# A change to a kernel

A Trainium2 kernel in raw Bass. Each change is traced through the code before it is run; then its result is given, and at the end why.

## The inputs

From the reference program:

~~~python
kernel_name = 'mk_gnn_ffn_d4_gnn_r32_3b1894'
~~~

The reference program's inputs, by name, type and shape:

~~~text
x: float32 [256, 768]
src: int32 [8192]
dst: int32 [8192]
edge_type_34: int32 [8192]
L0_gnn_W1: float32 [768, 6144]
L0_gnn_a_src1: float32 [8, 768]
L0_gnn_a_dst1: float32 [8, 768]
L0_gnn_b1: float32 [6144]
L0_gnn_W2: float32 [6144, 768]
L0_gnn_a_src2: float32 [1, 768]
L0_gnn_a_dst2: float32 [1, 768]
L0_gnn_b2: float32 [768]
L0_ffn_fc1_w: float32 [96, 768]
L0_ffn_fc1_b: float32 [96]
L0_ffn_fc2_w: float32 [768, 96]
L0_ffn_fc2_b: float32 [768]
L0_ffn_gate_pair: float32 [6, 2, 768]
L0_ffn_atom_in_w: float32 [5, 96, 768]
L0_ffn_atom_in_b: float32 [5, 96]
L0_ffn_atom_out_w: float32 [5, 768, 96]
L0_ffn_atom_out_b: float32 [5, 768]
L0_ffn_balance_bias: float32 [6, 2]
L1_gnn_W1: float32 [768, 6144]
L1_gnn_a_src1: float32 [8, 768]
L1_gnn_a_dst1: float32 [8, 768]
L1_gnn_b1: float32 [6144]
L1_gnn_W2: float32 [6144, 768]
L1_gnn_a_src2: float32 [1, 768]
L1_gnn_a_dst2: float32 [1, 768]
L1_gnn_b2: float32 [768]
L1_ffn_W1: float32 [512, 768]
L1_ffn_b1: float32 [512]
L1_ffn_W2: float32 [768, 512]
L1_ffn_b2: float32 [768]
L1_ffn_Wo: float32 [768, 768]
L1_ffn_bo: float32 [768]
L1_ffn_gamma: float32 [768]
L1_ffn_beta: float32 [768]
L2_gnn_W: float32 [768, 768]
L2_gnn_b: float32 [768]
L2_ffn_router_w: float32 [768, 8]
L2_ffn_router_b: float32 [8]
L2_ffn_w1: float32 [8, 768, 64]
L2_ffn_w2: float32 [8, 768, 64]
L2_ffn_w3: float32 [8, 64, 768]
L3_gnn_W_rel: float32 [34, 768, 768]
L3_gnn_W_root: float32 [768, 768]
L3_gnn_b_rgcn: float32 [768]
L3_gnn_W_gcn: float32 [768, 768]
L3_gnn_b_gcn: float32 [768]
L3_ffn_Wr: float32 [768, 8]
L3_ffn_br: float32 [8]
L3_ffn_W1: float32 [8, 768, 96]
L3_ffn_b1: float32 [8, 96]
L3_ffn_W2: float32 [8, 96, 768]
L3_ffn_b2: float32 [8, 768]
L3_ffn_ln_g: float32 [768]
L3_ffn_ln_b: float32 [768]
~~~

## The kernel

This version passes the check below. Parts that the changes do not touch are left out, as marked.

~~~python
from contextlib import ExitStack, contextmanager
import numpy as np
import concourse.bass as bass
from concourse import mybir
FP32 = mybir.dt.float32
BF16 = mybir.dt.bfloat16
FP32R = mybir.dt.float32r
INT32 = mybir.dt.int32
UINT32 = mybir.dt.uint32
ALU = mybir.AluOpType
ACT = mybir.ActivationFunctionType
AX = mybir.AxisListType
P = 128
N = 256
M = N // P
D = 768
# ... lines 17 to 20 left out
HEADS = 8
REL = 34
HALF = D // 2
NONE = -1.0e30
LN_EPS = 1e-5
DUMP = REL * N
ROWS = DUMP + 2 * N
NCLS, ATOMS, FH = 6, 5, 96
# ... lines 29 to 31 left out
class Steps:
    def __init__(self, eng, sem):
        self.eng, self.sem, self.base, self.n = eng, sem, 0, 0
    def __call__(self, ins):
        ins.then_inc(self.sem, 1)
        self.n += 1
        self.eng.wait_ge(self.sem, self.base + self.n)
    @contextmanager
    def loop(self, first, last, each):
        before = self.n
        with self.eng.Fori(first, last) as i:
            self.base, self.n = (i - first) * each + before, 0
            yield i
            assert self.n == each, self.n
        self.base, self.n = 0, before + (last - first) * each
def gnn_ffn_kernel(nc, t):
    ctx = ExitStack()
    with ctx:
        def sb(name, shape, dt=FP32):
            return ctx.enter_context(nc.sbuf_tensor(name, shape, dt))
        def sem(name):
            return ctx.enter_context(nc.semaphore(name))
# ... lines 54 to 56 left out
        x_sb = sb("x_sb", [P, M, D])
# ... lines 58 to 64 left out
        h_sb = z_b[:, :, :].rearrange("p (m a) n -> p m (a n)", m=M)
        neg_b = sb("neg_b", [P, K, N])
        xn = neg_b[:, :, :].rearrange("p (m a) n -> p m (a n)", m=M)
# ... lines 68 to 72 left out
        gamma_bc, beta_bc = a_bc[:, 0, :], a_bc[:, 1, :]
        bias_bc = sb("bias_bc", [P, D])
        hbias_bc = sb("hbias_bc", [P, D])
        b1c = sb("b1c", [P, 2, HEADS * K])
# ... lines 77 to 108 left out
        aT_hi = sb("aT_hi", [P, M, N], FP32R)
        aT_lo = sb("aT_lo", [P, M, N], FP32R)
        small = sb("small", [P, 8])
        stats = sb("stats", [P, M, 2, 6])
        mv = sb("mv", [P, M, 2])
        std = sb("std", [P, M])
        rstd = sb("rstd", [P, M])
        gp = h_sb[0:NCLS, :, :]
        bb = sb("bb", [NCLS, 2])
        gate = sb("gate", [NCLS, 40])
        wdiag = sb("wdiag", [NCLS, 2, NCLS])
# ... lines 120 to 125 left out
        lg = sb("lg", [P, 16, M, 8])
        outb = spare[:, 0:D].bitcast(BF16).rearrange("p (m n) -> p m n", m=M)
# ... lines 128 to 133 left out
        bank = [ctx.enter_context(nc.psum_tensor(f"bank{i}", [P, 512], FP32)) for i in range(8)]
        table = nc.dram_tensor("table", (ROWS, N), FP32, kind="Internal").ap()
        w_full = [sem("w_full_0"), sem("w_full_1")]
        w_high = [sem("w_high_0"), sem("w_high_1")]
        w_low = [sem("w_low_0"), sem("w_low_1")]
        w_used = sem("w_used")
        ld_x, ld_edge, ld_const = sem("ld_x"), sem("ld_edge"), sem("ld_const")
        ld_a, ld_bias = sem("ld_a"), sem("ld_bias")
        ld_mid, ld_gate = sem("ld_mid"), sem("ld_gate")
        ld_ct = [sem("ld_ct0"), sem("ld_ct1")]
        zeroed, cleared = sem("zeroed"), sem("cleared")
        dve_step, pool_step, act_step = sem("dve_step"), sem("pool_step"), sem("act_step")
        consts = sem("consts")
        e_hot, e_used, e_cnt, e_mask = sem("e_hot"), sem("e_used"), sem("e_cnt"), sem("e_mask")
        b_hot, b_key, b_same, b_tri, b_first, b_rows, b_kept = [sem("b_" + s) for s in ("hot", "key", "same", "tri", "first", "rows", "kept")]
        b_taken, b_turn, e_added = sem("b_taken"), sem("b_turn"), sem("e_added")
        e_cntT, e_deg, e_std, e_dinv = sem("e_cntT"), sem("e_deg"), sem("e_std"), sem("e_dinv")
        e_cntT_high, e_cntT_low = sem("e_cntT_high"), sem("e_cntT_low")
        seeded = sem("seeded")
        ln_var, ln_std, ln_xn, ln_t, ln_high, ln_low = [sem("ln_" + s) for s in ("var", "std", "xn", "t", "high", "low")]
        h_mm, h_kept, h_high, h_low = sem("h_mm"), sem("h_kept"), sem("h_high"), sem("h_low")
        scored, src_row, masked, exped, normed = [sem(s) for s in ("scored", "src_row", "masked", "exped", "normed")]
# ... lines 156 to 162 stand in the diff
        g_mm, g_kept, g_high, g_low, g_out = [sem("gcn_" + s) for s in ("mm", "kept", "high", "low", "out")]
        rw_high, rw_low = sem("rw_high"), sem("rw_low")
        r_norm, r_t, r_thigh, r_tlow, r_mm, r_high, r_low = [sem("rel_" + s) for s in ("norm", "t", "thigh", "tlow", "mm", "high", "low")]
        x_high, x_low = sem("x_high"), sem("x_low")
        stored = sem("stored")
        C_GAT, C_FFN0, C_FFN1, C_GCN2, C_FFN2, C_ROOT, C_REL, C_GCN3, C_FFN3 = (0, 20), 18, 38, 41, 42, 45, 46, 80, 81
        def nth(c):
            return c - 1 if c < C_GAT[1] else c - 3
        NTH_GAT = (0, 18)
# ... lines 172 to 174 left out
        WHOLE = (P, (3, 3), D)
        def used(c):
            return c + 3
        NCONST = 7
        LD_MID = {1: 16 * 3, 2: 16 * 6, 3: 16 * 11}
        def row_tiles(dram, n):
# ... lines 181 to 187 stand in the diff
        ZT = [flat(ap[0:FH + 1, 2:6, :])[:, 0:ATOMS * P] for ap in (hid_hi, hid_lo)]
        REL_A = [alpha, prob]
# ... lines 190 to 192 left out
        def _(sp):
            sp.dma_start(x_sb[:, :, :], row_tiles(t["x"], P)).then_inc(ld_x, 16)
            for j, name in enumerate(("src", "dst", "edge_type_34")):
                sp.dma_start(edge_i[:, j, :], t[name]).then_inc(ld_edge, 16)
            def load(n, dram, shape=WHOLE):
                rows_, tiles, cols = shape
                for p in range(2):
                    sp.wait_ge(w_high[p], n)
                    sp.wait_ge(w_low[p], n)
                    sp.dma_start(w_in[0:rows_, p, 0:tiles[p], 0:cols],
                                 row_tiles(dram, rows_)[:, p * tiles[0]:p * tiles[0] + tiles[p], :]).then_inc(w_full[p], 16)
            def load_chunk(c, dram):
                load(nth(c), dram, SHAPES.get(c, WHOLE))
            def gat(layer):
                w1, w2, n0 = t[f"L{layer}_gnn_W1"], t[f"L{layer}_gnn_W2"], NTH_GAT[layer]
                load(n0 + 1, w1[:, 0:D])
                if layer == 0:
                    sp.wait_ge(zeroed, 1)
# ... lines 211 to 228 left out
            with sp.Fori(0, REL) as r:
                load(r + nth(C_REL), t["L3_gnn_W_rel"][bass.ds(r * D, D), :])
            load_chunk(C_GCN3, t["L3_gnn_W_gcn"])
# ... lines 232 to 240 stand in the diff
            pool.memset(zrow[:, :], 0.0).then_inc(zeroed, 1)
            pool.memset(ones[:, :], 1.0).then_inc(consts, 1)
            pool.memset(zero[:, :], 0.0).then_inc(consts, 1)
            pool.memset(hat[:, :], 1.0).then_inc(w_used, 2)
# ... lines 245 to 260 left out
            def low(n, half, shape=WHOLE):
                rows_, tiles, cols = shape
                pool.wait_ge(w_high[1], n + 1)
                pool.tensor_tensor(w_lo[0:rows_, half, 3:3 + tiles[1], 0:cols], w_in[0:rows_, 1, 0:tiles[1], 0:cols],
                                   w_hi[0:rows_, half, 3:3 + tiles[1], 0:cols].bitcast(FP32), ALU.subtract).then_inc(w_low[1], 1)
# ... lines 266 to 275 left out
            def add(b, g):
# ... lines 277 to 279 left out
                pool.indirect_dma_start(
                    out=table, out_offset=bass.IndirectOffsetOnAxis(ap=row_i[:, g:g + 1], axis=0),
                    in_=rows[:, g, :], in_offset=None, compute_op=ALU.add).then_inc(e_added, 16)
# ... lines 283 to 286 left out
            def gat(layer):
                n0, b0 = NTH_GAT[layer], layer * HEADS
                def head(h):
                    low(h * 2 + (n0 + 2), 0)
                    batch(h + (b0 - 1))
                    low(h * 2 + (n0 + 3), 1)
# ... lines 293 to 303 left out
            pool.indirect_dma_start(
                out=table, out_offset=bass.IndirectOffsetOnAxis(ap=dump_i[:, :], axis=0),
                in_=zrow[:, :], in_offset=None, compute_op=ALU.add).then_inc(e_added, 16)
# ... lines 307 to 319 left out
        def _(pe):
# ... lines 321 to 335 left out
            def seed(banks):
                for b in banks:
# ... lines 338 to 350 stand in the diff
                for k in range(n):
                    last = mm3([(bank[b][:, c0:c1], rhs(k, o, o + c1 - c0)) for (b, c0, c1, o) in banks[m]],
                               lhs[k], k == 0, k == n - 1)
                return last
            def add(m, lhs, rhs, end=False):
# ... lines 356 to 392 left out
            def gat(layer):
                c0, n0, b0 = C_GAT[layer], NTH_GAT[layer], layer * HEADS
                def up(h, n, first=False):
                    weights(n)
                    for m, banks in ((0, (5, 6)), (1, (3, 4))):
                        if not first:
                            pe.wait_ge(z_kept, (h + HEADS * layer) * 3 + (-2 if m == 0 else 0))
# ... lines 400 to 407 left out
                        last.then_inc(*((h_mm, 1) if m == 0 else (w_used, 2 if first else 1)))
                def down(h, n, i0, i1, last_head=False):
                    for i in range(i0, i1):
                        m, k = i // K, i % K
                        if m == 0 and k % 2 == 0:
                            pe.wait_ge(hid_low, (h + HEADS * layer) * 3 + (k // 2 + 1))
# ... lines 414 to 418 left out
                    if i1 == M * K:
                        last.then_inc(w_used, 2 if last_head else 1)
# ... lines 421 to 452 left out
                pe.wait_ge(b_kept, 2 * HEADS + 2 * b0)
# ... lines 454 to 456 left out
                for m in range(M):
                    nodes(m, NODE_BANKS, [part(aT_hi, aT_lo, slice(0, P), sm, slice(m * P, (m + 1) * P)) for sm in range(M)],
                          of_h).then_inc(att2_mm, 1)
# ... lines 460 to 476 left out
            last.then_inc(f_mm[0], 1)
# ... lines 478 to 481 left out
            last.then_inc(w_used, 1)
            pe.wait_ge(f_dve[0], 3)
            mm(bank[5][0:FH + 1, 0:2 * NCLS], ones[0:NCLS, 0:FH + 1], flat(wdiag[:, :, :])).then_inc(f_mm[0], 1)
            pe.wait_ge(f_dve[0], 7)
            chunk(C_FFN0 + 1)
            hid0 = [part(hid_hi, hid_lo, slice(0, FH + 1), 0, slice(m * P, (m + 1) * P)) for m in range(M)]
            nodes(0, NODE_BANKS, [hid0[0]] + [(ZT[0][:, d * P:(d + 1) * P], ZT[1][:, d * P:(d + 1) * P]) for d in range(ATOMS)],
                  of_w(1, FH + 1)).then_inc(f_mm[0], 1)
            nodes(1, NODE_BANKS, [hid0[1]], of_w(1, FH + 1)).then_inc(w_used, 1)
# ... lines 491 to 506 left out
            pe.wait_ge(f_dve[1], 2)
            chunk(C_FFN1 + 1)
            columns(K, 1, hid_hi, hid_lo, INNER // P, 5, (f_mm[1], f_mm[1], w_used))
            pe.wait_ge(f_dve[1], 5)
            chunk(C_FFN1 + 2)
            nodes(0, NODE_BANKS, node_tile(xT_hi, xT_lo, 0, K), of_w(0)).then_inc(f_mm[1], 1)
            nodes(1, NODE_BANKS, node_tile(xT_hi, xT_lo, 1, K), of_w(0)).then_inc(w_used, 1)
            def gcn(s, half, c):
                chunk(c)
                nodes(0, NODE_BANKS, node_tile(xT_hi, xT_lo, 0, K), of_w(half)).then_inc(g_mm, 1)
                nodes(1, NODE_BANKS, node_tile(xT_hi, xT_lo, 1, K), of_w(half)).then_inc(w_used, 1)
# ... lines 518 to 522 left out
            def router(s):
# ... lines 524 to 528 left out
                last.then_inc(f_mm[s], 1)
# ... lines 530 to 533 left out
            for half, banks in ((0, (3, 4)), (1, (5, 7))):
# ... lines 535 to 539 left out
                last.then_inc(w_used, 1)
            pe.wait_ge(f_dve[2], 2)
            for j in range(2):
# ... lines 543 to 546 left out
                last.then_inc(f_mm[2], 1)
            pe.wait_ge(f_dve[2], 4)
            chunk(C_FFN2 + 2)
            nodes(0, NODE_BANKS, node_tile(hid_hi, hid_lo, 0, INNER // P), of_w(0)).then_inc(f_mm[2], 1)
            nodes(1, NODE_BANKS, node_tile(hid_hi, hid_lo, 1, INNER // P), of_w(0)).then_inc(w_used, 1)
# ... lines 552 to 555 left out
            add(1, node_tile(xT_hi, xT_lo, 1, K), of_w(1)).then_inc(w_used, 1)
# ... lines 557 to 570 left out
            def relation(r, half, ahead=True, end=False):
# ... lines 572 to 578 left out
                add(1, node_tile(*REL_T[half], 1, K), of_w(half), end).then_inc(w_used, 1)
# ... lines 580 to 588 left out
            gcn(1, 0, C_GCN3)
            transposed(8)
# ... lines 591 to 596 stand in the diff
                for e in (2 * j, 2 * j + 1):
                    for m in range(M):
                        last = pe.transpose(bank[3 + j][0:HID3 + 1, (e % 2) * N + m * P:(e % 2) * N + (m + 1) * P],
                                            ge[:, m, e, :], ident[:, :])
                last.then_inc(f_mm[3], 1)
            pe.wait_ge(f_dve[3], 7)
            chunk(C_FFN3 + 1)
            chunk(C_FFN3 + 2)
            for m in range(M):
                last = nodes(m, NODE_BANKS, [[ap[:, (e % 2) * N + m * P:(e % 2) * N + (m + 1) * P] for ap in HT3[e // 2]] for e in range(EXP3)],
                             lambda e, a, b: of_w(e // K, HID3 + 1)(e if e < K else (e - K) * 3, a, b))
# ... lines 608 to 613 stand in the diff
            act.dma_start(sbias[0:FH, 0:ATOMS + 1], t["ffn0_bias"]).then_inc(ld_const, 16)
            act.dma_start(sbias[:, 6:10], t["L1_ffn_b1"]).then_inc(ld_const, 16)
            act.dma_start(sbias[:, 10:16], t["L1_ffn_b2"]).then_inc(ld_const, 16)
            def row_bc(out, dram, mark):
                act.dma_start(out, dram.partition_broadcast(P)).then_inc(mark, 16)
# ... lines 619 to 624 left out
            def keep(out, ps, mark, func=ACT.Copy, **kw):
                act.activation(out, ps, func, **kw).then_inc(mark, 1)
            def high(n, free, half, shape=WHOLE):
                rows_, tiles, cols = shape
                act.wait_ge(w_used, free)
                for p in range(2):
                    act.wait_ge(w_full[p], n * 16)
# ... lines 632 to 642 stand in the diff
                    keep(flat(xT_hi[:, 2 * j:2 * j + 2, :]), bank[3 + j][:, :], ln_high)
            def attend(u, ahead):
# ... lines 645 to 650 left out
            def gat(layer, after):
                c0, n0, b0 = C_GAT[layer], NTH_GAT[layer], layer * HEADS
# ... lines 653 to 657 left out
                def head(h, ahead, first_head=False, last_head=False):
                    u = h + 9 * layer
                    for m, banks in ((0, (5, 6)), (1, (3, 4))):
                        if m == 0:
                            act.wait_ge(h_mm, h + (HEADS * layer + 1))
                        else:
                            act.wait_ge(w_used, h * 2 + used(c0))
                        for out, mark in ((h_sb, h_kept), (h_hi, h_high)):
                            for j in range(2):
                                keep(out[:, m, j * HALF:(j + 1) * HALF], bank[banks[j]][:, 0:HALF], mark)
                        if m == 0 and not first_head:
                            for j in range(2):
                                batch_rows(h + (b0 - 1), j)
                    if not last_head:
                        high(h * 2 + (n0 + 2), h * 2 + (c0 + 3), 0)
                    attend(u, ahead)
                    n2 = n0 + 2 * HEADS if last_head else h * 2 + (n0 + 3)
                    if last_head:
                        high(n2, h * 2 + (c0 + 4), 1)
                    a = (h + HEADS * layer) * 3
                    for j, b in enumerate((5, 3, 4)):
                        act.wait_ge(att_mm, a + (j + 1))
                        for k in (2 * j, 2 * j + 1):
                            last = act.activation(z_b[:, k, :], bank[b][:, (k % 2) * N:(k % 2 + 1) * N], ACT.Identity,
                                                  bias=b1_head[:, k:k + 1])
                        last.then_inc(z_kept, 1)
                    for j in range(3):
                        act.wait_ge(z_neg, a + (j + 1))
                        keep(neg_b[:, 2 * j:2 * j + 2, :], neg_b[:, 2 * j:2 * j + 2, :], z_exp, ACT.Exp)
                    if not last_head:
                        high(n2, h * 2 + (c0 + 4), 1)
                    for j in range(3):
                        act.wait_ge(elu, a + (j + 1))
                        keep(hid_hi[:, 2 * j:2 * j + 2, :], neg_b[:, 2 * j:2 * j + 2, :], hid_high)
# ... lines 692 to 697 left out
                act.wait_ge(w_used, used(c0 + 17))
                for m in range(M):
                    for out, mark in ((h_sb, h_kept), (h_hi, h_high)):
                        for (b, c0_, c1, o) in SUM_BANKS[m]:
                            keep(out[:, m, o:o + c1 - c0_], bank[b][:, c0_:c1], mark)
# ... lines 703 to 716 stand in the diff
            keep(gate[:, 8:11], gate[:, 0:3], f_act[0], ACT.Sqrt)
            act.wait_ge(f_dve[0], 2)
            keep(gate[:, 24:26], gate[:, 22:24], f_act[0], ACT.Exp)
            act.wait_ge(f_mm[0], 1)
            keep(hrow[0:FH, :], bank[3][0:FH, 0:N], f_act[0], ACT.Gelu, bias=sbias[0:FH, 0:1])
            act.wait_ge(w_used, used(C_FFN0))
            for a in range(ATOMS):
                keep(hat[0:FH, a * NCLS:(a + 1) * NCLS], bank[4][0:FH, a * NCLS:(a + 1) * NCLS], f_act[0], ACT.Gelu,
                     bias=sbias[0:FH, a + 1:a + 2])
            act.wait_ge(f_dve[0], 4)
            keep(hid_hi[0:FH + 1, 0, :], hrow, f_act[0])
# ... lines 728 to 737 stand in the diff
            row_bc(beta_bc[:, :], t["L1_ffn_beta"], ld_mid)
            row_bc(bias_bc[:, :], t["L2_gnn_b"], ld_bias)
            for c in range(INNER // P):
                act.wait_ge(*((f_mm[1], 1) if c < 2 else (w_used, used(C_FFN1))))
                for out in (z_b, hid_hi):
                    keep(out[:, c, :], bank[3 + c // 2][:, (c % 2) * N:(c % 2 + 1) * N], f_act[1], ACT.Relu,
                         bias=sbias[:, 6 + c:7 + c])
# ... lines 745 to 748 left out
            keep(sd[:, :], deg[:, :], e_std, ACT.Sqrt)
            for c in range(K):
                act.wait_ge(*((f_mm[1], 2 + c // 2) if c < 4 else (w_used, used(C_FFN1 + 1))))
                for out in (neg_b, xT_hi):
# ... lines 753 to 759 stand in the diff
                for m in range(M):
                    act.wait_ge(*((g_mm, s + 1) if m == 0 else (w_used, used(c))))
# ... lines 762 to 768 stand in the diff
            row_bc(hbias_bc[:, :], t["L3_gnn_b_rgcn"], ld_mid)
            gcn(0, C_GCN2)
# ... lines 771 to 777 stand in the diff
            keep(lg[:, 2, :, :], lg[:, 1, :, :], f_act[2], ACT.Exp)
            act.wait_ge(w_used, used(C_FFN2))
            for m in range(M):
                keep(flat(z_b[:, 2 * m:2 * m + 2, :]), bank[3 + m][:, :], f_act[2], ACT.Silu)
            high_chunk(C_FFN2 + 2)
            for j in range(2):
                act.wait_ge(f_mm[2], 2 + j)
                keep(flat(hid_hi[:, 2 * j:2 * j + 2, :]), bank[3 + j][:, :], f_act[2])
            high_chunk(C_ROOT)
            for m in range(M):
# ... lines 788 to 794 stand in the diff
            def load_counts(r, half):
                act.dma_start(ct[:, half, :, :], table[bass.ds(r * N, N), :].rearrange("(m p) n -> p m n", p=P))\
# ... lines 797 to 810 left out
            act.dma_start(rw[:, :].rearrange("p (k e) -> p k e", k=K), row_tiles(t["L3_ffn_Wr"], P)).then_inc(ld_mid, 16)
            row_bc(rb[:, :], t["L3_ffn_br"], ld_mid)
            row_bc(hbias_bc[:, :], t["L3_ffn_b1"], ld_mid)
            row_bc(gamma_bc[:, :], t["L3_ffn_ln_g"], ld_mid)
            row_bc(beta_bc[:, :], t["L3_ffn_ln_b"], ld_mid)
            high_chunk(C_FFN3)
            gcn(1, C_GCN3)
# ... lines 818 to 824 stand in the diff
            act.wait_ge(f_dve[3], 2)
            keep(h_sb[:, :, :], h_sb[:, :, :], f_act[3], ACT.Gelu_apprx_tanh)
            high_chunk(C_FFN3 + 2)
# ... lines 828 to 834 stand in the diff
            add_, mul, mx = ALU.add, ALU.mult, ALU.max
            def tt(out, a, b, op):
                return dve.tensor_tensor(out, a, b, op)
            def ts(out, a, s1, op0, s2=None, op1=None):
                return dve.tensor_scalar(out, a, s1, s2, op0, op1) if op1 is not None else dve.tensor_scalar(out, a, s1, None, op0)
            def dot(out, a, b, acc, op0=mul, op1=add_):
                return dve.tensor_tensor_reduce(out=out, in0=a, in1=b, scale=1.0, scalar=0.0, op0=op0, op1=op1, accum_out=acc)
            def low_of(out, whole, high_, mark):
                tt(out, whole, high_.bitcast(FP32), ALU.subtract).then_inc(mark, 1)
            def low(n, half, shape=WHOLE):
                rows_, tiles, cols = shape
                dve.wait_ge(w_high[0], n + 1)
                low_of(w_lo[0:rows_, half, 0:tiles[0], 0:cols], w_in[0:rows_, 0, 0:tiles[0], 0:cols],
# ... lines 848 to 873 stand in the diff
                    dve.wait_ge(ld_bias, 16 * (bias + 1))
                    for m in range(M):
                        last = tt(x_sb[:, m, :], x_sb[:, m, :], bias_bc[:, :], add_)
                    step(last)
            def scores(u, layer, ahead):
                dve.wait_ge(ld_a, u * 32 + 32)
                for j, m in ((0, 0), (1, 0), (0, 1), (1, 1)):
                    dve.wait_ge(h_kept, u * 4 + (2 * m + 2))
                    last = dot(junk[:, :], h_sb[:, m, :], a_bc[:, j, :], scal[:, 2 * j + m:2 * j + m + 1])
                    if (j, m) == (0, 1):
                        last.then_inc(scored, 1)
                        dve.wait_ge(scored, u + 1)
                    else:
                        step(last)
                dve.wait_ge(h_high, u * 4 + 4)
                low_of(h_lo[:, :, :], h_sb[:, :, :], h_hi[:, :, :], h_low)
                dve.wait_ge(src_row, u + 1)
                for m in range(M):
                    last = ts(score[:, m, :], bank[7][:, 0:N], scal[:, 2 + m:3 + m], add_)
                step(last)
                step(dve.scalar_tensor_tensor(flat(leaky[:, :, :]), flat(score[:, :, :]), 0.2, flat(score[:, :, :]), mul, mx))
                step(tt(flat(score[:, :, :]), flat(leaky[:, :, :]), flat(mask[:, :, :]), add_))
                dve.tensor_reduce(small[:, 0:M], score[:, :, :], AX.X, mx, negate=True).then_inc(masked, 1)
                ahead()
                for m in range(M):
                    dve.wait_ge(exped, u * 2 + m + 1)
                    last = dot(leaky[:, m, :], prob[:, m, :], cnt[:, layer, m, :], small[:, 2 + m:3 + m])
                step(last)
                if layer == 1:
                    step(ts(small[:, 2:4], small[:, 2:4], 1e-16, add_))
                step(dve.reciprocal(small[:, 4:6], small[:, 2:4]))
                for m in range(M):
                    last = ts(alpha[:, m, :], leaky[:, m, :], small[:, 4 + m:5 + m], mul)
                last.then_inc(normed, 1)
                dve.wait_ge(aT_high, u + 1)
                low_of(flat(aT_lo[:, :, :]), bank[7][:, :], flat(aT_hi[:, :, :]), aT_low)
            def batch_firsts(b):
# ... lines 911 to 915 left out
                tt(kdiag[:, :, :], same[:, :, :], tril[:, :].unsqueeze(1).to_broadcast([P, G, P]), mul).then_inc(b_tri, 1)
                dve.wait_ge(b_tri, b + 1)
                dve.wait_ge(b_taken, b + 1)
                dve.tensor_reduce(first[:, :], kdiag[:, :, :], AX.X, mx).then_inc(b_first, 1)
# ... lines 920 to 929 stand in the diff
                    last.then_inc(b_hot, 1)
                    if last_head:
                        low(n0 + 2 * HEADS, 1)
                    a = (h + HEADS * layer) * 3
                    for j in range(3):
                        dve.wait_ge(z_kept, a + (j + 1))
                        ts(flat(neg_b[:, 2 * j:2 * j + 2, :]), flat(z_b[:, 2 * j:2 * j + 2, :]), 0.0, ALU.min).then_inc(z_neg, 1)
                    for j in range(3):
                        dve.wait_ge(z_exp, a + (j + 1))
                        dve.scalar_tensor_tensor(flat(neg_b[:, 2 * j:2 * j + 2, :]), flat(neg_b[:, 2 * j:2 * j + 2, :]), -1.0,
                                                 flat(z_b[:, 2 * j:2 * j + 2, :]), add_, mx).then_inc(elu, 1)
                    if not last_head:
                        batch_firsts(b)
                    for j in range(3):
                        dve.wait_ge(hid_high, a + (j + 1))
                        low_of(hid_lo[:, 2 * j:2 * j + 2, :], neg_b[:, 2 * j:2 * j + 2, :], hid_hi[:, 2 * j:2 * j + 2, :], hid_low)
                    if last_head:
# ... lines 947 to 973 stand in the diff
            step(ts(spill[:, :], key[:, :], -1.0, mul, pcol[:, 0:1], add_))
            with dve.Fori(0, ET // (2 * G)) as i:
# ... lines 976 to 984 left out
            for j in range(2):
                last = dve.tensor_copy(flat(cnt[:, j, :, :]), bank[0][:, :])
            step(last)
            for m in range(M):
                last = tt(cnt[:, 0, m, m * P:(m + 1) * P], cnt[:, 0, m, m * P:(m + 1) * P], ident[:, :], add_)
# ... lines 990 to 996 stand in the diff
            step(dot(junk[0:NCLS, :], cls, cls, gate[:, 0:1]))
            for r in range(2):
# ... lines 999 to 1002 left out
            last.then_inc(f_dve[0], 1)
            dve.wait_ge(f_act[0], 1)
# ... lines 1005 to 1010 left out
            ts(gate[:, 22:24], gate[:, 20:22], gate[:, 19:20], add_).then_inc(f_dve[0], 1)
            dve.wait_ge(f_act[0], 2)
# ... lines 1013 to 1020 left out
            last.then_inc(f_dve[0], 1)
            dve.wait_ge(f_act[0], 3)
            step(dve.memset(hrow[FH:FH + 1, :], 1.0))
            dve.memset(hrow[:, 0:NCLS], 0.0).then_inc(f_dve[0], 1)
            step(dve.memset(zt, 0.0))
            dve.wait_ge(f_act[0], 4 + ATOMS)
            low_of(hid_lo[0:FH + 1, 0, :], hrow, hid_hi[0:FH + 1, 0, :], f_dve[0])
            dve.wait_ge(f_mm[0], 2)
            for d, n0, dn, s0, ds_, cnt_, r in [(3, 0, 2, 0, 1, 3, 0), (4, 1, 2, 0, 1, 3, 0)] + \
                    [(l, 2 * l, 1, 3, 1, 2, 1) for l in range(3)]:
                a0, da = s0 * NCLS + n0, ds_ * NCLS + dn
                last = tt(zt[:, d * P + n0:d * P + n0 + dn * (cnt_ - 1) + 1:dn], hat[:, a0:a0 + da * (cnt_ - 1) + 1:da],
                          bank[5][0:FH + 1, r * NCLS + n0:r * NCLS + n0 + dn * (cnt_ - 1) + 1:dn], mul)
            last.then_inc(f_dve[0], 1)
            dve.wait_ge(f_act[0], 5 + ATOMS)
# ... lines 1036 to 1064 stand in the diff
            low_chunk(C_FFN1 + 2)
            dve.tensor_reduce(deg[:, :], cnt[:, 0, :, :], AX.X, add_).then_inc(e_deg, 1)
            dve.wait_ge(e_cntT_high, 1)
            low_of(flat(cntT_lo[:, :, :]), bank[1][:, :], flat(cntT_hi[:, :, :]), e_cntT_low)
            dve.wait_ge(e_std, 1)
            dve.reciprocal(dinv[:, :], sd[:, :]).then_inc(e_dinv, 1)
            for j in range(3):
                dve.wait_ge(f_act[1], 8 + 4 * j + 4)
# ... lines 1073 to 1079 stand in the diff
                    dve.wait_ge(g_high, 4 * s + 2 * m + 2)
                    low_of(h_lo[:, m, :], h_sb[:, m, :], h_hi[:, m, :], g_low)
                dve.wait_ge(rw_high, s + 1)
                low_of(rw_lo[:, :], rw[:, :], rw_hi[:, :], rw_low)
            def gcn_out(s):
                for m in range(M):
                    dve.wait_ge(g_out, 2 * s + m + 1)
# ... lines 1087 to 1095 stand in the diff
            gcn_out(0)
            def bc(ap):
                return ap.to_broadcast([P, M, 8])
# ... lines 1099 to 1105 left out
            def route(s):
                dve.wait_ge(f_mm[s], 1)
                step(tt(lg[:, 0, :, :], bank[6][:, 0:M * 8].rearrange("p (m e) -> p m e", m=M),
                        rb[:, :].unsqueeze(1).to_broadcast([P, M, 8]), add_))
                step(dve.tensor_reduce(lg[:, 15, :, 0], lg[:, 0, :, :], AX.X, mx))
                tt(lg[:, 1, :, :], lg[:, 0, :, :], bc(lg[:, 15, :, 0:1]), ALU.subtract).then_inc(f_dve[s], 1)
                dve.wait_ge(f_act[s], 1)
# ... lines 1113 to 1119 stand in the diff
            dve.wait_ge(w_used, used(C_FFN2 + 1))
            for m, b in enumerate((5, 7)):
                last = tt(flat(neg_b[:, 2 * m:2 * m + 2, :]), flat(z_b[:, 2 * m:2 * m + 2, :]), bank[b][:, :], mul)
# ... lines 1123 to 1126 left out
            last.then_inc(f_dve[2], 1)
            low_chunk(C_FFN2 + 2)
            for j in range(2):
# ... lines 1130 to 1140 stand in the diff
                dve.wait_ge(ld_ct[half], landed)
                step(dve.tensor_reduce(small[:, 0:M], ct[:, half, :, :], AX.X, add_))
                step(ts(small[:, 2:4], small[:, 0:M], 1.0, mx))
# ... lines 1144 to 1159 left out
            dve.wait_ge(w_used, used(C_REL + REL - 1))
            for m in range(M):
                for (b, c0, c1, o) in SUM_BANKS[m]:
                    last = tt(xn[:, m, o:o + c1 - c0], bank[b][:, c0:c1], hbias_bc[:, o:o + c1 - c0], add_)
                last.then_inc(ln_xn, 1)
            transposed(7)
            low_chunk(C_FFN3)
# ... lines 1167 to 1173 stand in the diff
            first_max(8, 9)
            step(tt(lg[:, 13, :, 0], lg[:, 4, :, 0], lg[:, 9, :, 0], add_))
            step(dve.reciprocal(lg[:, 13, :, 1], lg[:, 13, :, 0]))
# ... lines 1177 to 1181 left out
            for m in range(M):
                dve.wait_ge(*((f_mm[3], 2) if m == 0 else (w_used, used(C_FFN3))))
                for (b, c0, c1, o) in NODE_BANKS[m]:
                    last = tt(h_sb[:, m, o:o + c1 - c0], bank[b][:, c0:c1], hbias_bc[:, o:o + c1 - c0], add_)
            last.then_inc(f_dve[3], 1)
            dve.wait_ge(f_act[3], 2)
            for m in range(M):
                dve.tensor_copy(ge[:, m, :, HID3], lg[:, 14, m, :])
                last = tt(ge[:, m, :, 0:HID3], h_sb[:, m, :].rearrange("p (e h) -> p e h", e=EXP3),
                          lg[:, 14, m, :].unsqueeze(2).to_broadcast([P, EXP3, HID3]), mul)
            last.then_inc(f_dve[3], 1)
            low_chunk(C_FFN3 + 2)
# ... lines 1194 to 1200 stand in the diff
    a = {name: np.asarray(v) for name, v in inputs.items()}
    arrays = {}
# ... lines 1203 to 1239 left out
~~~

## The check

Each version is built for the chip and then run in the instruction-level simulator with its race detector on. The run must end, and the outputs must be finite and agree with the reference within bounds. A version can fail by a data race, a semaphore race, a deadlock, NaN or inf, wrong values, a read of memory that it has not written, or a refusal by the build. The simulator fills memory that was never written with NaN and refuses most reads of bytes that still belong to an earlier tile. The race detector takes semaphore waits and drains, with what follows from them, as order. Queue order serves between TensorE's matmuls and transposes, except in the row-tile case below; on another engine it does not order a compute instruction's write after an earlier compute instruction's read, whatever the distance. It also counts as data races, when nothing orders them, two engines on one PSUM bank and 32-partition quadrant, reads included; two matmuls from different row tiles of one tiling mode into one bank and quadrant; and two Pool instructions in which different Q7 cores both read or both write the same 16 partitions, the cores being counted from each operand's start partition. A wait on an engine's compute instruction covers its earlier compute instructions. Most reads of SBUF or PSUM bytes last written under another tensor's name are refused, padding included.

## Change 1, to the kernel above

~~~diff
--- before.py
+++ after.py
@@ -156,7 +156,7 @@
         aT_mm, aT_high, aT_low = sem("aT_mm"), sem("aT_high"), sem("aT_low")
         hid_high, hid_low = sem("hid_high"), sem("hid_low")
         att_mm, z_kept, z_neg, z_exp, elu = sem("att_mm"), sem("z_kept"), sem("z_neg"), sem("z_exp"), sem("elu")
-        h2_mm, att2_mm, x_new = sem("h2_mm"), sem("att2_mm"), sem("x_new")
+        att2_mm, out_ready = sem("att2_mm"), sem("out_ready")
         f_mm = [sem(f"ffn{s}_mm") for s in range(4)]
         f_act = [sem(f"ffn{s}_act") for s in range(4)]
         f_dve = [sem(f"ffn{s}_dve") for s in range(4)]
@@ -181,7 +181,7 @@
             return dram.rearrange("(k p) n -> p k n", p=n)
         def flat(ap):
             return ap.rearrange("p a b -> p (a b)")
-        NODE_BANKS = [[(3, 0, 512, 0), (5, 0, 256, 512)], [(4, 0, 512, 0), (7, 0, 256, 512)]]
+        NODE_BANKS = [[(3, 0, 512, 0), (5, 0, 256, 512)], [(6, 0, 512, 0), (7, 0, 256, 512)]]
         SUM_BANKS = [[(0, 0, 512, 0), (2, 0, 256, 512)], [(1, 0, 512, 0), (2, 256, 512, 512)]]
         HT3 = [[flat(ap[0:HID3 + 1, 2 * j:2 * j + 2, :]) for ap in (hid_hi, hid_lo)] for j in range(3)] + \
               [[ap[0:HID3 + 1, 0, 0:512] for ap in (h_hi, h_lo)]]
@@ -232,9 +232,10 @@
             load_chunk(C_FFN3, t["L3_ffn_W1"])
             load_chunk(C_FFN3 + 1, t["ffn3_out"][0:K * (HID3 + 1), :])
             load_chunk(C_FFN3 + 2, t["ffn3_out"][K * (HID3 + 1):, :])
-            sp.wait_ge(x_new, 8)
-            sp.dma_start(row_tiles(t["out"], P), x_sb[:, :, :]).then_inc(stored, 16)
-            sp.wait_ge(stored, 16)
+            for m in range(M):
+                sp.wait_ge(out_ready, m + 1)
+                sp.dma_start(t["out"][m * P:(m + 1) * P, :], x_sb[:, m, :]).then_inc(stored, 16)
+            sp.wait_ge(stored, 16 * M)
         @block.gpsimd
         def _(pool):
             step = Steps(pool, pool_step)
@@ -338,13 +339,14 @@
                     last = mm(bank[b][:, :], zero[:, 0:P], zero[:, :], True, False, skip_group_check=True)
                 return last
             def transposed(i):
-                pe.wait_ge(ln_xn, 2 * i + 2)
-                for j in range(3):
-                    for k in (2 * j, 2 * j + 1):
-                        for m in range(M):
+                for m in range(M):
+                    pe.wait_ge(ln_xn, 2 * i + m + 1)
+                    for j in range(3):
+                        for k in (2 * j, 2 * j + 1):
                             last = pe.transpose(bank[3 + j][:, (k % 2) * N + m * P:(k % 2) * N + (m + 1) * P],
                                                 xn[:, m, k * P:(k + 1) * P], ident[:, :])
-                    last.then_inc(ln_t, 1)
+                        if m == M - 1:
+                            last.then_inc(ln_t, 1)
                 pe.wait_ge(ln_low, 3 * i + 3)
             def nodes(m, banks, lhs, rhs):
                 n = len(lhs)
@@ -591,6 +593,7 @@
             router(3)
             chunk(C_FFN3)
             nodes(0, NODE_BANKS, node_tile(xT_hi, xT_lo, 0, K), of_w(1)).then_inc(f_mm[3], 1)
+            pe.wait_ge(f_dve[3], 1)
             nodes(1, NODE_BANKS, node_tile(xT_hi, xT_lo, 1, K), of_w(1)).then_inc(w_used, 1)
             pe.wait_ge(f_dve[3], 3)
             for j in range(4):
@@ -608,6 +611,7 @@
                 last.then_inc(w_used, 1)
         @block.scalar
         def _(act):
+            act.dma_start(bias_bc[:, :], t["L0_gnn_b2"].partition_broadcast(P)).then_inc(ld_bias, 16)
             act.dma_start(b1c[:, 0, :], t["L0_gnn_b1"]).then_inc(ld_const, 16)
             act.dma_start(b1c[:, 1, :], t["L1_gnn_b1"]).then_inc(ld_const, 16)
             act.dma_start(bb[:, :], t["L0_ffn_balance_bias"]).then_inc(ld_const, 16)
@@ -632,11 +636,12 @@
                     keep(w_hi[0:rows_, half, 3 * p:3 * p + tiles[p], 0:cols], w_in[0:rows_, p, 0:tiles[p], 0:cols], w_high[p])
             def high_chunk(c):
                 high(nth(c), used(c - 2), c % 2, SHAPES.get(c, WHOLE))
-            row_bc(bias_bc[:, :], t["L0_gnn_b2"], ld_bias)
-            act.wait_ge(ld_const, 16 * 6)
-            def deviation(s):
-                act.wait_ge(ln_var, s + 1)
-                keep(std[:, :], mv[:, :, 1], ln_std, ACT.Sqrt, bias=LN_EPS)
+            deviations = [0]
+            def deviation(*tiles):
+                for m in tiles:
+                    deviations[0] += 1
+                    act.wait_ge(ln_var, deviations[0])
+                    keep(std[:, m:m + 1], mv[:, m, 1:2], ln_std, ACT.Sqrt, bias=LN_EPS)
             def transposed(i):
                 for j in range(3):
                     act.wait_ge(ln_t, 3 * i + j + 1)
@@ -703,14 +708,15 @@
                 high_chunk(c0 + 18)
                 attend(HEADS + 9 * layer, after)
                 high_chunk(c0 + 19)
-            deviation(0)
+            deviation(0, 1)
             transposed(0)
             high(1, 1, 0)
+            act.wait_ge(ld_const, 16 * 6)
             act.wait_ge(e_cnt, 1)
             load_heads(0, 0)
             gat(0, lambda: load_heads(1, 0))
             act.dma_start(gp[:, :, :], t["L0_ffn_gate_pair"]).then_inc(ld_gate, 16)
-            deviation(1)
+            deviation(0, 1)
             transposed(1)
             row_bc(bias_bc[:, :], t["L1_gnn_b2"], ld_bias)
             act.wait_ge(f_dve[0], 1)
@@ -728,10 +734,10 @@
             act.wait_ge(f_dve[0], 6)
             keep(ZT[0], zt, f_act[0])
             high(NTH_GAT[1] + 1, used(C_GAT[1] - 2), 0)
-            deviation(2)
+            deviation(0, 1)
             transposed(2)
             gat(1, lambda: None)
-            deviation(3)
+            deviation(0, 1)
             transposed(3)
             row_bc(hbias_bc[:, :], t["L1_ffn_bo"], ld_mid)
             row_bc(gamma_bc[:, :], t["L1_ffn_gamma"], ld_mid)
@@ -753,7 +759,7 @@
                     keep(out[:, c, :], bank[5 + c // 2][:, (c % 2) * N:(c % 2 + 1) * N], f_act[1], ACT.Identity,
                          bias=sbias[:, 10 + c:11 + c])
             high_chunk(C_GCN2)
-            deviation(4)
+            deviation(0, 0, 1, 1)
             high_chunk(C_FFN2)
             def gcn(s, c):
                 act.wait_ge(e_dinv, 1)
@@ -762,7 +768,6 @@
                     for out, mark in ((h_sb, g_kept), (h_hi, g_high)):
                         for (b, c0, c1, o) in NODE_BANKS[m]:
                             keep(out[:, m, o:o + c1 - c0], bank[b][:, c0:c1], mark, scale=dinv[:, m:m + 1])
-            deviation(5)
             transposed(4)
             act.dma_start(rw[:, :].rearrange("p (k e) -> p k e", k=K), row_tiles(t["L2_ffn_router_w"], P)).then_inc(ld_mid, 16)
             row_bc(rb[:, :], t["L2_ffn_router_b"], ld_mid)
@@ -771,7 +776,7 @@
             act.wait_ge(ld_mid, LD_MID[2])
             keep(rw_hi[:, :], rw[:, :], rw_high)
             high_chunk(C_FFN2 + 1)
-            deviation(6)
+            deviation(0, 1)
             transposed(5)
             row_bc(bias_bc[:, :], t["L3_gnn_b_gcn"], ld_bias)
             act.wait_ge(f_dve[2], 1)
@@ -788,7 +793,7 @@
                 act.wait_ge(*((f_mm[2], 4) if m == 0 else (w_used, used(C_FFN2 + 2))))
                 for (b, c0, c1, o) in NODE_BANKS[m]:
                     keep(outb[:, m, o:o + c1 - c0], bank[b][:, c0:c1], f_act[2])
-            deviation(7)
+            deviation(0, 1)
             transposed(6)
             keep(h_hi[:, :, :], xn[:, :, :], x_high)
             act.wait_ge(e_added, 16 * ET + 16)
@@ -818,7 +823,7 @@
             act.wait_ge(ld_mid, LD_MID[3])
             keep(rw_hi[:, :], rw[:, :], rw_high)
             high_chunk(C_FFN3 + 1)
-            deviation(8)
+            deviation(0, 1)
             transposed(8)
             act.wait_ge(f_dve[3], 1)
             keep(lg[:, 2, :, :], lg[:, 1, :, :], f_act[3], ACT.Exp)
@@ -828,7 +833,7 @@
             for j in range(4):
                 act.wait_ge(f_mm[3], 3 + j)
                 keep(HT3[j][0], bank[3 + j][0:HID3 + 1, :], f_act[3])
-            deviation(9)
+            deviation(0, 1)
         @block.vector
         def _(dve):
             step = Steps(dve, dve_step)
@@ -848,26 +853,23 @@
                        w_hi[0:rows_, half, 0:tiles[0], 0:cols], w_low[0])
             def low_chunk(c):
                 low(nth(c), c % 2, SHAPES.get(c, WHOLE))
-            def stats_of(buf):
-                for m in range(M):
-                    for j in range(2):
-                        last = dve.bn_stats(stats[:, m, j, :], buf[:, m, j * HALF:(j + 1) * HALF])
+            moments_taken = [0]
+            def moments(buf, m):
+                for j in range(2):
+                    last = dve.bn_stats(stats[:, m, j, :], buf[:, m, j * HALF:(j + 1) * HALF])
                 step(last)
-                for m in range(M):
-                    last = dve.bn_aggr(mv[:, m, :], flat(stats[:, m, :, :]))
-                last.then_inc(ln_var, 1)
-            def normalised(s, buf):
-                stats_of(buf)
-                dve.wait_ge(ln_std, s + 1)
-                step(dve.reciprocal(rstd[:, :], std[:, :]))
-                return [ts(xn[:, m, :], buf[:, m, :], mv[:, m, 0:1], ALU.subtract, rstd[:, m:m + 1], mul) for m in range(M)]
+                dve.bn_aggr(mv[:, m, :], flat(stats[:, m, :, :])).then_inc(ln_var, 1)
+                moments_taken[0] += 1
+                dve.wait_ge(ln_std, moments_taken[0])
+                step(dve.reciprocal(rstd[:, m:m + 1], std[:, m:m + 1]))
+            def normalise(m):
+                moments(x_sb, m)
+                ts(xn[:, m, :], x_sb[:, m, :], mv[:, m, 0:1], ALU.subtract, rstd[:, m:m + 1], mul).then_inc(ln_xn, 1)
             def transposed(i):
                 for j in range(3):
                     dve.wait_ge(ln_high, 3 * i + j + 1)
                     low_of(flat(xT_lo[:, 2 * j:2 * j + 2, :]), bank[3 + j][:, :], flat(xT_hi[:, 2 * j:2 * j + 2, :]), ln_low)
-            def norm(s, i, bias=None):
-                for ins in normalised(s, x_sb):
-                    ins.then_inc(ln_xn, 1)
+            def turned(i, bias=None):
                 dve.wait_ge(ln_xn, 2 * i + 2)
                 transposed(i)
                 if bias is not None:
@@ -920,10 +922,12 @@
             def gat(layer):
                 c0, n0 = C_GAT[layer], NTH_GAT[layer]
                 step(ts(flat(mask[:, :, :]), flat(cnt[:, layer, :, :]), 0.0, ALU.is_equal, NONE, mul))
-                def head(h, last_head=False):
+                def head(h, first_head=False, last_head=False):
                     b = h + HEADS * layer
                     step(dve.tensor_copy(b1_head[:, :], b1c[:, layer, bass.ds(h * K, K)]))
-                    scores(h + 9 * layer, layer, lambda: None if last_head else low(h * 2 + (n0 + 2), 0))
+                    scores(h + 9 * layer, layer, lambda: None if first_head or last_head else low(h * 2 + (n0 + 2), 0))
+                    if first_head:
+                        low(n0 + 2, 0)
                     for g in range(G):
                         dve.tensor_scalar(osrc[:, g, :], iota[:, :], edge_f[:, 0, bass.ds(b * G + g, 1)], None, ALU.is_equal)
                         last = dve.tensor_scalar(kdiag[:, g, :], ident[:, :], key[:, bass.ds(b * G + g, 1)], None, mul)
@@ -947,27 +951,26 @@
                         batch_firsts(b)
                     else:
                         low(h * 2 + (n0 + 3), 1)
-                with step.loop(0, HEADS - 1, 9 + layer) as h:
+                head(0, first_head=True)
+                with step.loop(1, HEADS - 1, 9 + layer) as h:
                     head(h)
-                head(HEADS - 1, True)
+                head(HEADS - 1, last_head=True)
                 scores(HEADS + 9 * layer, layer, lambda: low_chunk(c0 + 18))
                 low_chunk(c0 + 19)
                 for m in range(M):
                     dve.wait_ge(att2_mm, 2 * layer + m + 1)
-                    last = to_stream(m)
-                done(last)
+                    step(to_stream(m))
+                    normalise(m)
             def to_stream(m):
                 for (b, c0, c1, o) in NODE_BANKS[m]:
                     last = tt(x_sb[:, m, o:o + c1 - c0], x_sb[:, m, o:o + c1 - c0], bank[b][:, c0:c1], add_)
                 return last
-            blocks = [0]
-            def done(last):
-                blocks[0] += 1
-                last.then_inc(x_new, 1)
-                dve.wait_ge(x_new, blocks[0])
             dve.wait_ge(consts, NCONST)
             dve.wait_ge(ld_x, 16)
-            norm(0, 0, bias=0)
+            for m in range(M):
+                normalise(m)
+            turned(0, bias=0)
+            dve.wait_ge(ld_const, 16 * 6)
             dve.wait_ge(ld_edge, 48)
             step(dve.tensor_copy(edge_f[:, :, :], edge_i[:, :, :]))
             step(dve.scalar_tensor_tensor(key[:, :], edge_f[:, 2, :], float(N), edge_f[:, 1, :], mul, add_))
@@ -990,7 +993,7 @@
             last.then_inc(e_mask, 1)
             dve.wait_ge(e_mask, 1)
             gat(0)
-            norm(1, 1)
+            turned(1)
             cls = xn[0:NCLS, 0, :]
             dve.wait_ge(ld_const, 16 * 6)
             dve.wait_ge(ld_gate, 16)
@@ -1036,29 +1039,28 @@
             low_of(ZT[1], zt, ZT[0], f_dve[0])
             low(NTH_GAT[1] + 1, 0)
             dve.wait_ge(f_mm[0], 3)
-            to_stream(0)
+            step(to_stream(0))
+            normalise(0)
             dve.wait_ge(w_used, used(C_FFN0 + 1))
-            done(to_stream(1))
-            norm(2, 2, bias=1)
+            step(to_stream(1))
+            normalise(1)
+            turned(2, bias=1)
             gat(1)
-            def affine_out(s, banks_ready, bias):
-                for m in range(M):
-                    banks_ready(m)
-                    for (b, c0, c1, o) in NODE_BANKS[m]:
-                        if bias:
-                            last = tt(h_sb[:, m, o:o + c1 - c0], bank[b][:, c0:c1], hbias_bc[:, o:o + c1 - c0], add_)
-                        else:
-                            last = dve.tensor_copy(h_sb[:, m, o:o + c1 - c0], bank[b][:, c0:c1])
+            def plus_beta():
+                for m in range(M):
+                    last = tt(x_sb[:, m, :], x_sb[:, m, :], beta_bc[:, :], add_)
                 step(last)
-                step(normalised(s, h_sb)[-1])
-                for buf, op in ((gamma_bc, mul), (beta_bc, add_)):
-                    for m in range(M):
-                        last = tt(xn[:, m, :], xn[:, m, :], buf[:, :], op)
-                    step(last)
-                for m in range(M):
-                    last = tt(x_sb[:, m, :], x_sb[:, m, :], xn[:, m, :], add_)
-                done(last)
-            norm(3, 3)
+            def affine_out(m, bias):
+                for (b, c0, c1, o) in NODE_BANKS[m]:
+                    if bias:
+                        last = tt(h_sb[:, m, o:o + c1 - c0], bank[b][:, c0:c1], hbias_bc[:, o:o + c1 - c0], add_)
+                    else:
+                        last = dve.tensor_copy(h_sb[:, m, o:o + c1 - c0], bank[b][:, c0:c1])
+                step(last)
+                moments(h_sb, m)
+                step(dve.scalar_tensor_tensor(h_sb[:, m, :], h_sb[:, m, :], mv[:, m, 0:1], gamma_bc[:, :], ALU.subtract, mul))
+                return dve.scalar_tensor_tensor(x_sb[:, m, :], h_sb[:, m, :], rstd[:, m:m + 1], x_sb[:, m, :], mul, add_)
+            turned(3)
             for j in range(2):
                 dve.wait_ge(f_act[1], 4 * j + 4)
                 low_of(hid_lo[:, 2 * j:2 * j + 2, :], z_b[:, 2 * j:2 * j + 2, :], hid_hi[:, 2 * j:2 * j + 2, :], f_dve[1])
@@ -1073,7 +1075,11 @@
                 low_of(xT_lo[:, 2 * j:2 * j + 2, :], neg_b[:, 2 * j:2 * j + 2, :], xT_hi[:, 2 * j:2 * j + 2, :], f_dve[1])
             low_chunk(C_GCN2)
             dve.wait_ge(ld_mid, LD_MID[1])
-            affine_out(4, lambda m: dve.wait_ge(*((f_mm[1], 4) if m == 0 else (w_used, used(C_FFN1 + 2)))), True)
+            plus_beta()
+            for m in range(M):
+                dve.wait_ge(*((f_mm[1], 4) if m == 0 else (w_used, used(C_FFN1 + 2))))
+                step(affine_out(m, True))
+                normalise(m)
             def gcn_low(s):
                 for m in range(M):
                     dve.wait_ge(g_kept, 4 * s + 2 * m + 2)
@@ -1087,9 +1093,10 @@
                     for (b, c0, c1, o) in NODE_BANKS[m]:
                         xs = x_sb[:, m, o:o + c1 - c0]
                         last = dve.scalar_tensor_tensor(xs, bank[b][:, c0:c1], dinv[:, m:m + 1], xs, mul, add_)
-                done(last)
+                    step(last)
+                    normalise(m)
             dve.wait_ge(e_dinv, 1)
-            norm(5, 4, bias=2)
+            turned(4, bias=2)
             low_chunk(C_FFN2)
             gcn_low(0)
             low_chunk(C_FFN2 + 1)
@@ -1113,7 +1120,7 @@
                 step(dve.tensor_reduce(lg[:, 15, :, 1], lg[:, 2, :, :], AX.X, add_))
                 step(dve.reciprocal(lg[:, 15, :, 2], lg[:, 15, :, 1]))
                 step(tt(lg[:, 3, :, :], lg[:, 2, :, :], bc(lg[:, 15, :, 2:3]), mul))
-            norm(6, 5)
+            turned(5)
             route(2)
             first_max(3, 4)
             dve.wait_ge(f_act[2], 3)
@@ -1130,11 +1137,11 @@
                 dve.wait_ge(f_act[2], 4 + j)
                 low_of(flat(hid_lo[:, 2 * j:2 * j + 2, :]), bank[3 + j][:, :], flat(hid_hi[:, 2 * j:2 * j + 2, :]), f_dve[2])
             low_chunk(C_ROOT)
-            dve.wait_ge(f_act[2], 9)
             for m in range(M):
-                last = dve.scalar_tensor_tensor(x_sb[:, m, :], outb[:, m, :], lg[:, 4, m, 0:1], x_sb[:, m, :], mul, add_)
-            done(last)
-            norm(7, 6, bias=3)
+                dve.wait_ge(f_act[2], 7 + 2 * m)
+                step(dve.scalar_tensor_tensor(x_sb[:, m, :], outb[:, m, :], lg[:, 4, m, 0:1], x_sb[:, m, :], mul, add_))
+                normalise(m)
+            turned(6, bias=3)
             dve.wait_ge(x_high, 1)
             low_of(h_lo[:, :, :], xn[:, :, :], h_hi[:, :, :], x_low)
             def shares(half, landed):
@@ -1167,7 +1174,7 @@
             gcn_low(1)
             low_chunk(C_FFN3 + 1)
             gcn_out(1)
-            norm(8, 8)
+            turned(8)
             route(3)
             first_max(3, 4)
             step(dve.scalar_tensor_tensor(lg[:, 8, :, :], lg[:, 7, :, :], -2.0, lg[:, 3, :, :], mul, add_))
@@ -1194,7 +1201,11 @@
             for j in range(4):
                 dve.wait_ge(f_act[3], 3 + j)
                 low_of(HT3[j][1], bank[3 + j][0:HID3 + 1, :], HT3[j][0], f_dve[3])
-            affine_out(9, lambda m: dve.wait_ge(w_used, used(C_FFN3 + 1 + m)), False)
+            plus_beta()
+            for m in range(M):
+                dve.wait_ge(w_used, used(C_FFN3 + 1 + m))
+                affine_out(m, False).then_inc(out_ready, 1)
+                dve.wait_ge(out_ready, m + 1)
 def kernel(**inputs):
     import concourse.bacc as bacc
     from concourse.bass_utils import run_bass_kernel_spmd
~~~

### Trace

1. The diff in order.
- Semaphores: `h2_mm`, `x_new` go, `out_ready` comes.
- `NODE_BANKS[1]` takes bank 6 in place of bank 4.
- SP stores `out` per tile on `out_ready`.
- PE `transposed` goes tile by tile on `ln_xn`. A wait on `f_dve[3]` is added after FFN3's first `nodes`.
- ACT: first `bias_bc` load earlier, `ld_const` wait later, `deviation` per tile.
- DVE: `moments`, `normalise`, `turned` replace `norm`. `gat` peels head 0, and its first `low` moves.
- DVE: `plus_beta` and a new `affine_out`. Each block's stream update, except the last block's, normalises its tile at once.

2. Are the `deviation` orders matched? ACT: (0,1) for start, gat 0, FFN0 and gat 1, then (0,0,1,1), then (0,1) for gcn 0, FFN2, gcn 1 and the end. DVE: start 0,1; each gat end 0,1; FFN0 0,1; FFN1 `affine_out(0)`, `normalise(0)`, `affine_out(1)`, `normalise(1)`, hence 0,0,1,1; then gcn_out(0), FFN2, gcn_out(1), final affine. Both total 20, column for column. Each `ln_var` n+1 follows DVE's wait on `ln_std` n, so no wait meets a foreign increment.

3. Do `std`, `mv`, `rstd`, `stats` race in 0,0? First use: `bn_aggr` writes mv[:,0], ACT reads it and writes std[:,0], DVE waits, reciprocal is stepped. `affine_out` reads mv and rstd, and its last instruction is wrapped in `step`. Only then does `normalise(0)` rewrite stats[:,0], mv[:,0], rstd[:,0]. ACT's second std[:,0] write follows the second `ln_var`, after the stepped reciprocal. The Trainium skill's VectorE page says the drain does not make a same-engine read-after-write safe; here bn_stats is stepped, and bn_aggr to the consumer is ordered through `ln_var` and `ln_std`. The unwaited `ts` of normalise(0) touches tile 0 alone, and later steps cover it.

4. Is `ln_xn` still right? Each normalise adds 1. PE i=0 waits 1 then 2; i=4 waits 9 then 10; i=7 waits 15 and 16, fed by the old per-tile increments; i=8 waits 17, 18. `ln_t` comes only in the m=1 pass, once per j, so 3 per call. DVE's `turned` waits 2i+2 before adding bias to x_sb, which closes the write after normalise's read.

5. Can the early m=0 transposes overwrite banks 3, 4, 5 still being read? With m=1 in banks 6 and 7, the tile-1 result is elsewhere.
- Gat end: DVE read banks 3, 5 in stepped `to_stream(0)`. Bank 4's last ACT reads lead through `z_kept`, exp, elu and `hid_low` to `down`; `b_kept` is awaited at 16 + 16·layer.
- FFN0: ACT read bank 4 for `hat` before `f_dve[0]` 7, which PE awaited.
- FFN1: bank 4 held hidden columns, read before `f_act[1]` 8 and f_dve[1] 2.
- FFN2: f_act counts are 1 exp, 3 silu, 5 hid, 7 after outb tile 0, 9 after tile 1. `7 + 2 * m` matches. Tile-0 reads of banks 3, 5 are over, and bank 4 was freed by `f_dve[2]` 4.
- i=7: DVE reads banks 1, 2 while PE writes 3 to 5; different banks.
The PSUM page's bank-by-quadrant rule is met at each.

6. Can bank 6 be overwritten too soon? FFN1 columns use banks 5, 6, 7; PE waits `f_dve[1]` 5, whose third xT `low_of` follows f_act 20. Router 2 writes bank 6, route reads it before f_dve[2] 1, and FFN2 output waits 4. Router 3: route's stepped read of bank 6 precedes f_dve[3] 1, exactly the new PE wait. Is that wait a cycle? Route needs only `f_mm[3]` 1 from the router, already issued, and f_dve[3] 1 needs no ACT exp. No cycle. FFN3 transposes use banks 3 to 6; f_dve[3] 3 lies after DVE's bank-6 read, and 7 is after the four lows. First `up` of gat 1 writes bank 6 with no z_kept wait, but `transposed(2)` needed ln_xn 6, after to_stream(1). Batch matmul banks stand in left-out lines; `b_kept` precedes the att2 nodes.

7. Is `xn` tile 0 written while read? xn is `neg_b`. At gat end its ACT readers were awaited by `hid_high`, and DVE's own lows have steps after them. PE's concurrent tile-1 nodes read aT or cntT with h_hi/h_lo, or hid, or xT. FFN2's transposes of neg_b are complete once f_act[2] reaches 5. Other aliases of neg_b, if any, are in left-out lines.

8. Does `affine_out` compute the same? plus_beta adds beta; (h − mean)·gamma, then ·rstd + x. Same formula, reassociated. h_sb write, bn_stats and in-place product are each stepped. Gamma and beta of layer 1 are under LD_MID[1] = 48, which is hbias, gamma, beta. For the end, ACT waits LD_MID[3] = 176 before rw_hi and DVE waits `rw_high`, so the loads are ordered. Reload of hbias_bc by ACT follows transposed(4), thus ln_xn 10, thus both affine reads.

9. Does peeling head 0 break Steps? Per head: b1_head 1, three dots 4, score, leaky, mask 7, sums 8, reciprocal 9, plus one for layer 1: 9 + layer. Loop (1,7) uses base (i−1)·each + before, where `before` includes head 0. Middle i=4 has base before + 3·each. The end adds 6·each. Batch index is 0 + 8·layer, as the first trip was.

10. Does the later `low(n0 + 2, 0)` hang? It waits w_high from ACT's `high`, issued before `attend`. Its consumer is the next head's `up`, which in the printed waits needs z_kept of the present head, so comes after attention. SP's next load waits w_low, but ACT needs that load only after its exps. DVE scores need nothing from it.

11. Moved loads: the six const DMAs are b1c twice, bb, sbias three; ACT and DVE both await 96 before use. bias_bc's first load still gives ld_bias 16 before `turned(0, bias=0)`. The next load follows ACT's transposed(1), after that addition.

12. Store: out_ready 1 follows x_sb tile 0 and its DMA reads only tile 0 while DVE works on tile 1; out_ready 2 likewise. Stored is awaited at 32 only. The shapes are [128, 768] on both sides, row m·128 + p.

13. No fault was found. The riskiest access is FFN3's tile-1 output into bank 6 against route's read of router results; `pe.wait_ge(f_dve[3], 1)` closes it. What remains uncertain is aliases and batch banks in unprinted lines. The forecast is a pass.

Verdict before the run: it passes the check (chance of passing: 84 in 100).

### Result

The version passed the check.

## Why change 1 passed

A near version failed with a data race:

~~~text
RaceCondition: Single-core race (core 0)
READ(b1c) without proper synchronization with prior op WRITE(b1c) that updates ld_const to 16, but this READ only waited on ld_const >= 0. The prior op is SDMA packets on HWDGE queue of Activation (qActDynamicHW) engines 0,1,2,3,4,5,6,7,8,9,10,11,12,13,14,15 (#1 on engine 0).
Prior Instruction I-3410 : ACT DMACopy out=[dt.float32@b1c_set:[[96, 128], [1, 48]]] in=[dt.float32@L0_gnn_b1_set:[[48, 128], [1, 48]]] queue=qActDynamicHW mode=Copy oob_is_err=True cce_op=AluOpType.bypass single_packet=False ant_dge_precooked=True  update:S[ld_const]+=16
[cut]
~~~

From that version to this one (the hunks that bear on the fault; 12 others are left out):

~~~diff
--- before.py
+++ after.py
@@ -952,4 +971,5 @@
                 normalise(m)
             turned(0, bias=0)
+            dve.wait_ge(ld_const, 16 * 6)
             dve.wait_ge(ld_edge, 48)
             step(dve.tensor_copy(edge_f[:, :, :], edge_i[:, :, :]))
~~~

The easiest place to break was the first read of `b1c`. Before the change, `act.wait_ge(ld_const, 16 * 6)` stood ahead of ACT's `deviation(0)`, so DVE inherited the loads' completion through its `ln_std` wait. The change moves that ACT wait behind `transposed(0)`, so neither `ln_std` nor `ln_high` carries it any more.

DVE's first `b1c` read is `dve.tensor_copy(b1_head[:, :], b1c[:, layer, bass.ds(h * K, K)])` in head 0. It precedes the `h_kept` wait in `scores`. The added `dve.wait_ge(ld_const, 16 * 6)` after `turned(0, bias=0)` covers it: six DMAs of 16 make 96.

The near version lacks DVE's wait; where its ACT wait stands is not printed. Its message names the write of `b1c` from `L0_gnn_b1` and a read that waited only on `ld_const >= 0`. It does not print the reader, which is likely this copy. The 12 other hunks are not printed and are marked as not bearing on the fault. In the version that passed, ACT's first `deviation(0, 1)` runs before ACT's wait and cannot carry the loads' completion.

The deciding rule comes from the code and the message: the reader must be ordered after the DMA's completion, here by a wait chain from the full DMA count. The DMA page agrees that only the full increment means the data landed.

On a chip. No chip run of this version is shown, and a pass in the simulator leaves that open.

The trace in hindsight. The forecast was right. Step 11 decided it: "ACT and DVE both await 96 before use" is true, and 6 × 16 = 96. It does not say that the old order reached DVE through `ln_std`, nor that the DVE wait is now the only cover of head 0's copy; step 13 ranks bank 6 as the riskiest instead. Recounted: 20 deviations on each side, 9 + `layer` steps per head, six loop trips, and `f_act[2]` counts of 7 and 9 all agree. Steps 6 and 7 leaned on left-out lines for batch banks and `neg_b` aliases; the pass settles those doubts for the simulator.

To carry over. When a DMA-completion wait is moved later on one engine, list every other engine that inherited it through that engine's semaphores, and check that each is still ordered after the DMA's completion, as by its own wait or another wait chain, before its first use of the loaded buffer.
